# A change to a kernel

A Trainium2 kernel in raw Bass. Each change is traced through the code before it is run; then its result is given, and at the end why.

## The inputs

From the reference program:

~~~python
kernel_name = 'mk_adaln_ffn_d2_seqx_r4_790d44'
~~~

The reference program's inputs, by name, type and shape:

~~~text
x: float32 [4, 512, 512]
fside_BxSxS_0: float32 [4, 512, 512]
cond_512: float32 [4, 128]
L0_cond_w: float32 [512]
L0_cond_u: float32 [512]
L0_ffn_router_scale: float32 [512]
L0_ffn_gate_w: float32 [512, 8]
L0_ffn_gate_up: float32 [8, 512, 1024]
L0_ffn_down: float32 [8, 512, 512]
L0_ffn_per_expert_scale: float32 [8]
L1_cond_w: float32 [512]
L1_cond_u: float32 [512]
L1_ffn_Wg: float32 [512, 8]
L1_ffn_w1: float32 [8, 512, 2048]
L1_ffn_w2: float32 [8, 2048, 512]
~~~

## The kernel

This version passes the check below. Parts that the changes do not touch are left out, as marked.

~~~python
from contextlib import ExitStack, nullcontext
import numpy as np
import concourse.bass as bass
from concourse import mybir
F32 = mybir.dt.float32
F32R = mybir.dt.float32r
BF16 = mybir.dt.bfloat16
I32 = mybir.dt.int32
U32 = mybir.dt.uint32
ALU = mybir.AluOpType
ACT = mybir.ActivationFunctionType
AX = mybir.AxisListType
P = 128
B, T, D = 4, 512, 512
S = B * T
NT = S // P
KD = D // P
TB = T // P
E = 8
NQ = B * KD
F0 = 512
F1 = 2048
CAP = 640
NG = 40
NTAB = NG + 4
ROWS = E * CAP
HROWS = S + P
DW = D + E
HC = 256
NC1 = F1 // HC
W3, W4, WB = 3 * P, 4 * P, CAP - 3 * P
PART = ((0, W4), (W4, WB))
LIM = (W3, W4)
NTX = CAP // P
LAST = (4, 3, 0, 1, 2)
NGRP = E * F1 // P // 4
NCH = 2 * NGRP
LATE = 8
F_LATE = 4 * NGRP - LATE
C_LATE = NCH - LATE // 2
TURNS = ((0, 1), (2, 3), (4,), ())
KJ = 2 * NT
NZ = 3
XRD = 3
NGD = NG - 1
E30 = float(np.exp(np.float64(30.0)))
CLIP = 30.0
assert NG * P == ROWS and 2 * S // P + E - 1 <= NGD
ROUTE_A, ROUTE_B = NT // 2 + 3, NT // 2 + 5
AHEAD = 4
PAIR = 2 * P
ROUTE = ((0, 0, NT), (1, 0, NT // 2), (1, NT // 2, NT))
def static_wait(eng, sem, value):
    if isinstance(value, int) and value <= 0:
        return
    eng.wait_ge(sem, value)
def adaln_moe_kernel(nc, x, x_t, fs_t, params, rowpar, gu, dn, wc, out):
    ctx = ExitStack()
    with ctx:
        def sb(name, shape, dt):
            return ctx.enter_context(nc.sbuf_tensor(name, shape, dt))
        def sem(name):
            return ctx.enter_context(nc.semaphore(name))
        hbuf = [nc.dram_tensor(f"hbuf{l}", (HROWS, DW), F32, kind="Internal").ap() for l in range(2)]
        ek_d = nc.dram_tensor("ek_d", (NQ, P, T), F32, kind="Internal").ap()
        ekv_d = nc.dram_tensor("ekv_d", (NQ, P, T), F32, kind="Internal").ap()
        eu_d = nc.dram_tensor("eu_d", (NQ, P, T), F32, kind="Internal").ap()
        ratio_d = nc.dram_tensor("ratio_d", (NQ, P, TB, P), F32, kind="Internal").ap()
        ident = sb("ident", [P, P], F32)
        tri = sb("tri", [P, P], BF16)
        ones = sb("ones", [P, P], BF16)
        iota_e = sb("iota_e", [P, E], F32)
        iota_m = sb("iota_m", [P, NT], F32)
        iota_t = sb("iota_t", [P, NTAB], F32)
        one8 = sb("one8", [P, E], F32)
        iota_c = sb("iota_c", [P, P], BF16)
        part_i = sb("part_i", [P, 1], I32)
        part = sb("part", [P, 1], F32)
        padrow = sb("padrow", [P, 1], F32)
        jrel = sb("jrel", [P, KJ], F32)
        sloti = sb("sloti", [P, 2, NT], I32)
        hif = sb("hif", [P, 2, NT], F32)
        lof = sb("lof", [P, 2, NT], F32)
        prel = sb("prel", [P, 2, NT], F32)
        idx = [sb(f"idx{l}", [P, NG], I32) for l in range(2)]
        idxt = sb("idxt", [P, NG], F32)
        wd = sb("wd", [P, 2], F32)
        wf = sb("wf", [P, 2, NTX], F32)
        par = sb("par", [P, 5 * KD + 2 * KD * E], F32)
        rowp = sb("rowp", [P, B * P + E], F32)
        w_col = [par[:, 0:KD], par[:, 2 * KD:3 * KD]]
        u_col = [par[:, KD:2 * KD], par[:, 3 * KD:4 * KD]]
        rs_col = par[:, 4 * KD:5 * KD]
        gate = [par[:, 5 * KD + l * KD * E:5 * KD + (l + 1) * KD * E].rearrange("p (k e) -> p k e", k=KD)
                for l in range(2)]
        gate0s = sb("gate0s", [P, KD, E], F32)
        tsum = sb("tsum", [P, B], F32)
        tf = sb("tf", [P, B], F32)
        half = sb("half", [P, B], F32)
        gsc = sb("gsc", [P, B], F32)
        ew = sb("ew", [P, 2, KD], F32)
        dcy = sb("dcy", [P, 2, KD], F32)
        ssq = sb("ssq", [P, NT], F32)
        rms = sb("rms", [P, NT], F32)
# ... lines 105 to 124 left out
        eidi = sb("eidi", [P, NTAB], I32)
        chgi = sb("chgi", [P, NTAB], I32)
        vali = sb("vali", [P, NTAB], I32)
        moref = sb("moref", [P, 3, E + 1], F32)
        more = sb("more", [P, 3, E + 1], I32)
        slotf = sb("slotf", [P, 2, NT], F32)
        over = sb("over", [P, 2, NT], F32)
# ... lines 132 to 139 left out
        h_rows = at(0, "h_rows", [P, NT, D], F32)
        sgT = at(32, "sgT", [P, NQ, T], F32)
        zero = at(64, "zero", [P, DW], F32)
        iota_i = at(66.25, "iota_i", [P, P], I32)
# ... lines 144 to 153 left out
        sqj = at(a_at + 8, "sqj", [P, D], F32)
        dec0 = at(a_at + 10, "dec0", [P, B, KD], F32)
        wgu = at(0, "wgu", [P, 4, KD, 2 * F0], F32R)
        wdn = at(64, "wdn", [P, 4, KD, D], F32R)
        HK = KD // 2
        HALVES = (slice(0, HK), slice(HK, KD))
        def place_of(w, n):
            return w[:, bass.ds(n, 1), :, :].rearrange("p o k f -> p (o k) f")
        wplace = cmp_m[:, :, :].rearrange("p e j -> p (e j)")[:, 0:NTAB].bitcast(I32)
# ... lines 163 to 169 left out
        yb = [at(d_at + 120 + 2 * i, f"yb{i}", [P, D], F32) for i in range(2)]
        rgu = [at(d_at + 124 + 16 * i, f"rgu{i}", [P, KD, 2 * F0], F32) for i in range(2)]
        rdn = [at(d_at + 156 + 8 * i, f"rdn{i}", [P, KD, D], F32) for i in range(2)]
# ... lines 173 to 175 left out
        xin = [at(64 + 2 * i, f"xin{i}", [P, D], F32) for i in range(8)]
        rin = [at(d_at + (172 if i < 8 else 108) + 2 * i, f"rin{i}", [P, D], F32) for i in range(NT)]
        def tables(kb, l):
            return (at(kb, f"ohlo{l}", [P, 2, NT, P], BF16), at(kb + 8, f"ohhi{l}", [P, 2, NT, NG], BF16),
                    at(kb + 10.5, f"idxv{l}", [P, 2, NT, 2, NG], BF16))
        ohlo, ohhi, idxv = zip(tables(d_at + 140, 0), tables(32, 1))
        XTh = at(64, "XTh", [P, 2, KD, CAP], F32R)
        XTl = at(84, "XTl", [P, 2, KD, CAP], F32R)
        hth = [at(kb, f"hth{i}", [P, W4 + WB], F32R) for i, kb in enumerate((112, 115, 20, 23, 32, 35, 38, 41))]
        htl = [at(kb, f"htl{i}", [P, W4 + WB], F32R) for i, kb in enumerate((118, 121, 26, 29, 44, 47, 50, 53))]
        xg = [at(2.0625 * i, f"xg{i}", [P, DW], F32) for i in range(NTX)]
        yo = [at(128 + 2 * i, f"yo{i}", [P, D], F32) for i in range(5)]
# ... lines 188 to 192 left out
        def w1c(w, p):
# ... lines 194 to 197 left out
        def w2_place(c):
            return c % 2 if c < NCH - 2 else 2 + c % 2
        bank = [ctx.enter_context(nc.psum_tensor(f"bank{i}", [P, 512], F32)) for i in range(8)]
# ... lines 201 to 209 left out
        IDXB = [bank[6][:, 128:128 + 2 * NG], bank[0][:, 0:2 * NG]]
# ... lines 211 to 222 left out
        s_zout = sem("zero_filled")
# ... lines 224 to 227 left out
        s_idxp, s_idx = sem("slot_tokens_summed"), sem("slot_tokens")
        s_cw, s_cws = sem("token_weights"), [sem(f"token_weights_stored{l}") for l in range(2)]
        s_const = sem("pool_constants")
# ... lines 231 to 273 left out
        f_xg = [sem(f"F_rows_in{i}") for i in range(NTX)]
        f_w = [sem(f"F_weights_in{i}") for i in range(2)]
        f_wh1, f_wl1 = sem("F_w1_hi"), sem("F_w1_lo")
# ... lines 277 to 281 left out
        f_yo = sem("F_y_added")
# ... lines 283 to 290 left out
        def _(sp):
# ... lines 292 to 311 left out
            def store_h(b):
                sp.wait_ge(s_h, (b + 1) * KD)
                sp.dma_start(hbuf[0][b * T:(b + 1) * T, 0:D].rearrange("(j p) d -> p j d", p=P),
                             h_rows[:, b * TB:(b + 1) * TB, :]).then_inc(s_hs[0], 16)
            load_k(0)
            load_k(1)
            load_x(0)
            load_k(2)
            load_x(1)
            load_k(3)
            for q in range(NQ):
                b, ct = divmod(q, KD)
                store_e(q)
                if q + 4 < NQ:
                    load_k(q + 4)
                if q < 2:
                    load_x(q + 2)
                if q == 2:
                    sp.wait_ge(s_zero, 1)
                    for l in range(2):
                        sp.dma_start(hbuf[l][S:HROWS, :], zero[:, :]).then_inc(s_zout, 16)
                    sp.dma_start(out[S:HROWS, :], zero[:, 0:D]).then_inc(s_zout, 16)
                if ct == 3:
                    copy_x(b)
                    if b >= 1:
                        store_h(b - 1)
            store_h(B - 1)
            def store_cw(l):
                sp.wait_ge(s_cw, l + 1)
                sp.dma_start(hbuf[l][0:S, D:DW].rearrange("(j p) e -> p j e", p=P), prob[:, :, :])\
                  .then_inc(s_cws[l], 16)
            stage_ended(sp, end_c[0])
            half_cols = (slice(0, HK * 2 * F0), slice(HK * 2 * F0, KD * 2 * F0))
            for h in range(2):
                sp.dma_start(rgu[0][:, HALVES[h], :].rearrange("p k f -> p (k f)"), gu[0][:, half_cols[h]])\
                  .then_inc(d_rgu[0][h], 16)
            sp.dma_start(rdn[0][:, :, :].rearrange("p k f -> p (k f)"), dn[0]).then_inc(d_rdn[0], 16)
            store_cw(0)
            for p in range(2):
                sp.wait_ge(s_eko[p], 16 * NQ // 2)
# ... lines 352 to 355 left out
            def load_gu(t, p):
                e = sp.value_load(eidi[0:1, bass.ds(t, 1)], min_val=0, max_val=E - 1)
                c = sp.value_load(chgi[0:1, bass.ds(t, 1)], min_val=0, max_val=1)
                static_wait(sp, d_lgu, 2 * t - 2)
                for h in range(2):
                    sp.dma_start(rgu[p][:, HALVES[h], :].rearrange("p k f -> p (k f)"),
                                 gu[bass.ds(e, 1)].rearrange("o p f -> (o p) f")[:, half_cols[h]], cond=c,
                                 bounds_check="skip_entire_dma").then_inc(d_rgu[p][h], 16)
            def load_dn(t, p):
                e = sp.value_load(eidi[0:1, bass.ds(t, 1)], min_val=0, max_val=E - 1)
                c = sp.value_load(chgi[0:1, bass.ds(t, 1)], min_val=0, max_val=1)
                static_wait(sp, d_ldn, t - 1)
                sp.dma_start(rdn[p][:, :, :].rearrange("p k f -> p (k f)"),
                             dn[bass.ds(e, 1)].rearrange("o p f -> (o p) f"), cond=c,
                             bounds_check="skip_entire_dma").then_inc(d_rdn[p], 16)
# ... lines 371 to 418 left out
            for j in range(NT):
                sp.wait_ge(e_h, j + 1)
                sp.dma_start(hbuf[1][j * P:(j + 1) * P, 0:D], h_rows[:, j, :]).then_inc(s_hs[1], 16)
# ... lines 422 to 428 left out
            with sp.Fori(0, NGRP - 2) as G:
                for p in range(2):
                    load_w(2 * G + 2 + p, 2 * G + 2 + p, p)
            for p in range(2):
                sp.wait_ge(f_wl1, C_LATE + p + 1)
                sp.wait_ge(f_wl2v, p + 1)
                sp.dma_start(wrw[p][:, :], wc[NCH - 2 + p]).then_inc(f_w[p], 16)
# ... lines 436 to 438 left out
            sp.wait_ge(f_yo, 16 * NG)
        @block.gpsimd
        def _(pl):
            g = nc.gpsimd
            g.memset(zero[:, :], 0.0).then_inc(s_zero, 1)
            g.memset(ident[:, :], 0.0).then_inc(s_const, 1)
            g.memset(tri[:, :], 1.0).then_inc(s_const, 1)
            g.memset(ones[:, :], 1.0).then_inc(s_const, 1)
            g.memset(one8[:, :], 1.0).then_inc(s_const, 1)
            g.memset(tick[:, :], 0.0).then_inc(s_const, 1)
            g.iota(iota_i[:, :], [[1, P]], base=0, channel_multiplier=0).then_inc(s_const, 1)
            g.iota(part_i[:, :], [[0, 1]], base=0, channel_multiplier=1).then_inc(s_const, 1)
            pl.wait_ge(s_const, 7)
            g.affine_select(out=ident[:, :], in_=ident[:, :], compare_op=ALU.not_equal, fill=1.0, base=0,
                            pattern=[[-1, P]], channel_multiplier=1).then_inc(s_const, 1)
            g.affine_select(out=tri[:, :], in_=tri[:, :], compare_op=ALU.is_gt, fill=0.0, base=0,
                            pattern=[[1, P]], channel_multiplier=-1).then_inc(s_const, 1)
            g.tensor_copy(iota_t[:, :], iota_i[:, 0:NTAB]).then_inc(s_const, 1)
            g.tensor_copy(iota_c[:, :], iota_i[:, :]).then_inc(s_const, 1)
            g.tensor_copy(part[:, :], part_i[:, :]).then_inc(s_const, 1)
            pl.wait_ge(s_const, 12)
            g.tensor_copy(iota_e[:, :], iota_t[:, 0:E]).then_inc(s_const, 1)
            g.tensor_scalar(iota_m[:, :], iota_t[:, 0:NT], float(P), None, ALU.mult).then_inc(s_const, 1)
            g.tensor_scalar(padrow[:, :], part[:, :], float(S), None, ALU.add).then_inc(s_const, 1)
            for k in range(2):
                g.tensor_scalar(jrel[:, k * NT:(k + 1) * NT], iota_t[:, 0:NT], float(-NT), None, ALU.add)\
                 .then_inc(s_const, 1)
            def carry_wait(c):
                g.tensor_tensor(tick[0:1, c:c + 1], tick[0:1, 0:1], tick[0:1, 0:1], ALU.add)
            def bonus(q):
                p = q % 2
                pl.wait_ge(s_e1, q + 1)
                static_wait(pl, s_db, q - 1)
                static_wait(pl, s_eko[p], 16 * (q // 2))
                g.tensor_scalar(cA["ek"][:, p, :], cA["e1"][:, p, :], E30, None, ALU.min).then_inc(s_ek, 1)
                static_wait(pl, s_nb, q - 1)
                static_wait(pl, s_kvo[p], 16 * (q // 2))
                pl.wait_ge(s_ek, q + 1)
                g.tensor_tensor(cA["ekv"][:, p, :], cA["ek"][:, p, :], cA["kT"][:, q % 4, :], ALU.mult)\
                 .then_inc(s_ekv, 1)
                pl.wait_ge(s_e20, q + 1)
                g.tensor_scalar(cA["e20"][:, q % 4, :], cA["e20"][:, q % 4, :], E30, None, ALU.min).then_inc(s_e2c, 1)
                static_wait(pl, s_np, q - 3)
                pl.wait_ge(s_e2c, q + 1)
                g.tensor_tensor(cA["e2k"][:, q % 4, :], cA["e20"][:, q % 4, :], cA["kT"][:, q % 4, :], ALU.mult)\
                 .then_inc(s_e2k, 1)
            def inverse_check(q):
                pl.wait_ge(s_r0, q + 1)
                static_wait(pl, s_rat, q - 1)
                g.tensor_tensor(cA["t"][:, q % 2, :], cA["dm"][:, q % 2, :], cA["r0"][:, q % 2, :], ALU.mult)\
# ... lines 489 to 494 left out
            def shifted(n, j0, j1):
                js, nj = slice(j0, j1), j1 - j0
# ... lines 497 to 500 left out
            def token_terms(n):
                l, j0, j1 = ROUTE[n]
                js, nj = slice(j0, j1), j1 - j0
                for k in range(2):
                    rel = jrel[:, k * NT + j0:k * NT + j1]
                    pl.wait_ge(s_hi, 2 * n + k + 1)
                    g.tensor_tensor(idxv[l][:, k, js, 0, :], ohhi[l][:, k, js, :],
                                    rel.unsqueeze(2).to_broadcast([P, nj, NG]), ALU.mult)
                    g.tensor_tensor(idxv[l][:, k, js, 1, :], ohhi[l][:, k, js, :],
                                    prel[:, k, js].unsqueeze(2).to_broadcast([P, nj, NG]), ALU.mult).then_inc(s_iv, 1)
            stage_ended(pl, end_c[0])
            pl.wait_ge(s_sq, NT)
            g.tensor_scalar(rstd[:, :], ssq[:, :], 1.0 / D, 1e-6, ALU.mult, ALU.add).then_inc(s_ms, 1)
# ... lines 514 to 516 left out
            g.tensor_tensor(ex9[:, :, :], ex9[:, :, :], rms[:, :].unsqueeze(2).to_broadcast([P, NT, E + 1]), ALU.mult)\
             .then_inc(s_lx, 1)
            pl.wait_ge(s_ex, 3)
            g.tensor_tensor(prob[:, :, :], ex9[:, :, 0:E], rsm[:, :].unsqueeze(2).to_broadcast([P, NT, E]), ALU.mult)\
             .then_inc(s_ex, 1)
            pl.wait_ge(s_ex, 4)
            g.tensor_tensor(prob[:, :, :], prob[:, :, :],
                            rowp[:, B * P:B * P + E].unsqueeze(1).to_broadcast([P, NT, E]), ALU.mult).then_inc(s_cw, 1)
            token_terms(0)
            pl.wait_ge(s_zout, 16 * NZ)
            pl.wait_ge(s_hs[0], 16 * B)
            pl.wait_ge(s_cws[0], 16)
            pl.wait_ge(s_idx, 1)
            def gather_d(t):
# ... lines 531 to 533 left out
                g.indirect_dma_start(xr[n][:, :], None, hbuf[0][:, :],
                                     bass.IndirectOffsetOnAxis(idx[0][:, t:t + 1], 0),
                                     bounds_check=HROWS - 1, oob_is_err=False).then_inc(d_xr[n], 16)
            def scatter_d(t):
# ... lines 538 to 540 left out
                g.indirect_dma_start(out[:, :], bass.IndirectOffsetOnAxis(idx[0][:, t:t + 1], 0), yb[t % 2][:, :], None,
                                     bounds_check=HROWS - 1, oob_is_err=True, compute_op=ALU.add).then_inc(d_yo, 16)
# ... lines 543 to 549 left out
            for t in range(NGD):
# ... lines 551 to 559 left out
                else:
                    if cond:
                        pl.wait_ge(c_nb, i)
                        g.tensor_tensor(cD["nf"][:, :], cD["nf"][:, :], cD["nb"][:, :], ALU.add).then_inc(c_s1, 1)
                    scatter_d(t - 1)
                    if cond:
                        pl.wait_ge(c_db, i)
                        g.tensor_tensor(cD["df"][:, :], cD["df"][:, :], cD["db"][:, :], ALU.add).then_inc(c_s2, 1)
                        pl.wait_ge(c_dd, i)
                        pl.wait_ge(c_s2, i)
                        g.tensor_tensor(cD["df"][:, :], cD["df"][:, :], cD["dd"][:, :], ALU.add).then_inc(c_den, 1)
                    if cond:
                        g.tensor_tensor(cD["e21"][:, :], cD["dd"][:, :], cD["kT"][:, :], ALU.mult).then_inc(c_dv, 1)
                        pl.wait_ge(c_dv, i)
                        pl.wait_ge(c_s1, i)
                        static_wait(pl, c_rat, i - 1)
                        g.tensor_tensor(cD["num"][:, :], cD["nf"][:, :], cD["e21"][:, :], ALU.add).then_inc(c_num, 1)
            scatter_d(NGD - 1)
            pl.wait_ge(d_yo, 16 * NGD)
            stage_ended(pl, end_d)
            def gather_f(e):
                for j in range(NTX):
                    if e >= 1:
                        pl.wait_ge(f_xl, NTX * (e - 1) + j + 1)
                    g.indirect_dma_start(xg[j][:, :], None, hbuf[1][:, :],
                                         bass.IndirectOffsetOnAxis(idx[1][:, NTX * e + j:NTX * e + j + 1], 0),
                                         bounds_check=HROWS - 1, oob_is_err=False).then_inc(f_xg[j], 16)
# ... lines 587 to 593 stand in the diff
            def lo_w(half_of, wh_sem, wl_sem, c, p):
                pl.wait_ge(wh_sem, c + 1)
                g.tensor_tensor(half_of(wcl, p), half_of(wrw, p), half_of(wch, p).bitcast(F32), ALU.subtract)\
                 .then_inc(wl_sem, 1)
            lo_w(w1c, f_wh1, f_wl1, 0, 0)
            lo_w(w2c, f_wh2, f_wl2, 0, 0)
            token_terms(1)
            shifted(1, 0, NT // 2)
            shifted(2, NT // 2, NT)
            pl.wait_ge(s_ex, 7)
            g.tensor_tensor(prob[:, :, :], ex9[:, :, 0:E], rsm[:, :].unsqueeze(2).to_broadcast([P, NT, E]), ALU.mult)\
             .then_inc(s_cw, 1)
            token_terms(2)
            pl.wait_ge(s_hs[1], 16 * NT)
            pl.wait_ge(s_cws[1], 16)
            pl.wait_ge(s_idx, 2)
            gather_f(0)
            lo_w(w1c, f_wh1, f_wl1, 1, 1)
            for G in range(NGRP):
                e, g4 = divmod(G, NGRP // E)
                if g4 == 0 and e + 1 < E:
                    gather_f(e + 1)
                added = range(4 * g4, min(4 * g4 + 4, NTX)) if e >= 1 else ()
                if 2 * G + 1 < C_LATE:
                    lo_w(w2c, f_wh2, f_wl2, 2 * G + 1, 1)
                for j in added[0:1]:
                    scatter_f(e - 1, j)
                if 2 * G + 2 < NCH:
                    lo_w(w1c, f_wh1, f_wl1, 2 * G + 2, 0)
                for j in added[1:2]:
                    scatter_f(e - 1, j)
                if 2 * G + 2 < C_LATE:
                    lo_w(w2c, f_wh2, f_wl2, 2 * G + 2, 0)
                for j in added[2:3]:
                    scatter_f(e - 1, j)
                if 2 * G + 3 < NCH:
                    lo_w(w1c, f_wh1, f_wl1, 2 * G + 3, 1)
                for j in added[3:4]:
                    scatter_f(e - 1, j)
            for n, j in enumerate(LAST):
                scatter_f(E - 1, j, n)
            pl.wait_ge(f_yo, 16 * NG)
            stage_ended(pl, end_f)
        @block.scalar
        def _(act):
            s = nc.scalar
            act.wait_ge(s_vset, 3)
            s.activation(tf[:, :], tsum[:, :], ACT.Sigmoid).then_inc(s_aset, 1)
            act.wait_ge(s_par, 32)
# ... lines 643 to 693 left out
            act.wait_ge(s_const, 8)
# ... lines 695 to 724 left out
            def hi_gu(t, p, n_in, h):
                c = act.value_load(chgi[0:1, bass.ds(t, 1)], min_val=0, max_val=1)
# ... lines 727 to 731 left out
                with act.If(c):
                    n = act.value_load(wplace[0:1, bass.ds(t, 1)], min_val=0, max_val=2)
                    s.activation(place_of(wgu, n)[:, HALVES[h], :], rgu[p][:, HALVES[h], :], ACT.Copy)
                s.activation(tick[0:1, 2 + 9 * h:3 + 9 * h], tick[0:1, 0:1], ACT.Copy).then_inc(d_hgu, 1)
            def hi_dn(t, p, n_in):
                c = act.value_load(chgi[0:1, bass.ds(t, 1)], min_val=0, max_val=1)
# ... lines 738 to 741 left out
                with act.If(c):
                    n = act.value_load(wplace[0:1, bass.ds(t, 1)], min_val=0, max_val=2)
# ... lines 744 to 800 left out
            def hi_w(half_of, wh_sem, c, p, n_in):
                act.wait_ge(f_w[p % 2], 16 * n_in)
                s.activation(half_of(wch, p), half_of(wrw, p % 2), ACT.Copy).then_inc(wh_sem, 1)
            for j in range(NT):
# ... lines 805 to 809 left out
                if j == 6:
                    hi_w(w1c, f_wh1, 0, 0, 1)
                if j == 7:
                    hi_w(w2c, f_wh2, 0, 0, 1)
# ... lines 814 to 831 left out
            for st in range(NTX):
                hi_xg(st, 0, slice(st * P, (st + 1) * P), TXS[st % 2])
            act.wait_ge(s_hs[1], 16 * NT)
            hi_w(w1c, f_wh1, 1, 1, 1)
            hi_h(0)
            for G in range(NGRP):
                e, g = divmod(G, 4)
                for q in range(4):
                    f = 4 * G + q
                    turns = TURNS[q] if g == 3 and e + 1 < E else ()
                    for j in turns[0:1]:
                        hi_xg(NTX * (e + 1) + j, 1 - e % 2, slice(j * P, (j + 1) * P), TXF)
                    if f + 1 < 4 * NGRP:
                        hi_h(f + 1)
                    for j in turns[1:2]:
                        hi_xg(NTX * (e + 1) + j, 1 - e % 2, slice(j * P, (j + 1) * P), TXF)
                    if q == 0:
                        hi_w(w2c, f_wh2, 2 * G + 1, w2_place(2 * G + 1), G + 1)
                    if q == 1 and 2 * G + 2 < NCH:
                        hi_w(w1c, f_wh1, 2 * G + 2, 0, G + 2)
                    if q == 2 and 2 * G + 2 < NCH:
                        hi_w(w2c, f_wh2, 2 * G + 2, w2_place(2 * G + 2), G + 2)
                    if q == 3 and 2 * G + 3 < NCH:
                        hi_w(w1c, f_wh1, 2 * G + 3, 1, G + 2)
                if g == 3:
                    static_wait(act, f_yo, 16 * NTX * e)
                    for n, j in enumerate(range(NTX) if e + 1 < E else LAST):
                        act.wait_ge(f_y, 4 * G + 4 if e + 1 < E else F_LATE + 1 + n)
                        s.activation(yo[j][:, :], bank[j][:, :], ACT.Copy,
                                     scale=wf[:, e % 2, j:j + 1]).then_inc(f_ye, 1)
            stage_ended(act, end_f)
        @block.tensor
        def _(pe):
            m = nc.tensor
            def turn_rows(bank_, rows, np_=P, width=P):
                for k in range(KD):
                    last = m.transpose(bank_[:, k * width:(k + 1) * width], rows(k), ident[0:np_, 0:np_])
                return last
            def turn_h(j):
                static_wait(pe, s_hte, j - 1)
                turn_rows(HTB[j % 2], lambda k: h_rows[:, j, k * P:(k + 1) * P]).then_inc(s_ht, 1)
# ... lines 873 to 886 left out
            pe.wait_ge(s_const, 17)
# ... lines 888 to 923 left out
            def ranks(n):
                l, j0, j1 = ROUTE[n]
# ... lines 926 to 928 left out
                m.matmul(RK[:, j0 * E:j1 * E], tri[:, :], msk[:, j0:j1, :].rearrange("p j e -> p (j e)"),
                         start=True, stop=False, skip_group_check=True)
                for j in range(j1 - 1):
                    c = max(j + 1, j0)
                    last = m.matmul(RK[:, c * E:j1 * E].rearrange("p (j e) -> p j e", e=E), ones[:, :],
                                    msk[:, j:j + 1, :].to_broadcast([P, j1 - c, E]),
                                    start=False, stop=(j == j1 - 2), skip_group_check=True)
                last.then_inc(s_rk, 1)
                if l == 1 and j1 == NT:
                    totals()
            def slot_tokens(n):
                l, j0, j1 = ROUTE[n]
                for k in range(2):
                    pe.wait_ge(s_oh, 2 * n + k + 1)
                    pe.wait_ge(s_iv, 2 * n + k + 1)
                    for j in range(j0, j1):
                        last = m.matmul(IDXB[l], ohlo[l][:, k, j, :],
                                        idxv[l][:, k, j, :, :].rearrange("p n g -> p (n g)"),
                                        start=(j0 == 0 and k == 0 and j == 0), stop=(j1 == NT and k == 1 and j == NT - 1),
                                        skip_group_check=True)
                if j1 == NT:
# ... lines 950 to 981 left out
            def down(t, p, n):
# ... lines 983 to 985 left out
                terms = list(products(p, ath, atl, place_of(wdn, n), place_of(wdn, n + 1), (YD,), D))
# ... lines 987 to 993 left out
            def place_now(t):
                return pe.value_load(wplace[0:1, bass.ds(t, 1)], min_val=0, max_val=2)
            def some_rows(t):
                if t >= NGD - 2 * S // P:
                    return nullcontext()
                return pe.If(pe.value_load(vali[0:1, bass.ds(t, 1)], min_val=0, max_val=1))
# ... lines 1000 to 1033 left out
            def hidden_part(bank_, sub, wp, xp, c, n):
                for k in range(KD):
                    for i, (w, a) in enumerate(((wch, XTh), (wch, XTl), (wcl, XTh))):
                        last = m.matmul(bank_[:, 0:n], w1c(w, wp)[:, k, sub * P:(sub + 1) * P],
# ... lines 1038 to 1108 left out
            def row_counts(e):
                return [pe.value_load(more[0:1, n, bass.ds(e, 1)], min_val=0, max_val=1) for n in range(3)]
            pe.wait_ge(s_more, 1)
            counts0 = row_counts(0)
            for st in range(NTX):
                turn_xg(st, st, 1, TXS[st % 2], st - 1)
            def hidden_first(four, five, not_four):
                pe.wait_ge(f_wl1, 1)
                hidden_part(bank[5], 0, 0, 0, 0, W3)
                pe.wait_ge(f_xl, NTX)
# ... lines 1119 to 1125 left out
            def stage_f(e, g, last, now, after):
                G, ep = 4 * e + g, e % 2
                for q in range(4):
                    f = 4 * G + q
                    turns = TURNS[q] if last and after else ()
                    for j in turns[0:1]:
                        turn_xg(j, j, e + 2, TXF, NTX * (e + 1) + j)
                    if q == 1:
                        pe.wait_ge(f_wl1, 2 * G + 2)
                    if q == 3 and (after or not last):
                        pe.wait_ge(f_wl1, 2 * G + 3)
                    ahead = last and q == 3
                    if ahead and after:
                        pe.wait_ge(f_xl, NTX * (e + 2))
# ... lines 1140 to 1142 left out
                    for j in turns[1:2]:
                        turn_xg(j, j, e + 2, TXF, NTX * (e + 1) + j)
                    if q == 0:
                        pe.wait_ge(f_wl2, 2 * G + 1)
                    if q == 2:
                        pe.wait_ge(f_wl2, 2 * G + 2)
# ... lines 1149 to 1163 left out
        def _(dve):
# ... lines 1165 to 1168 left out
            v.tensor_reduce(tsum[:, :], rowp[:, 0:B * P].rearrange("p (b t) -> p b t", b=B), AX.X, ALU.add)\
             .then_inc(s_vset, 1)
            dve.wait_ge(s_aset, 1)
            v.tensor_scalar(half[:, :], tf[:, :], 0.5, 0.5, ALU.mult, ALU.add).then_inc(s_vset, 1)
            v.tensor_scalar(gsc[:, :], tf[:, :], -0.2, -0.8, ALU.mult, ALU.add).then_inc(s_vset, 1)
            dve.wait_ge(s_aset, 4)
            dve.wait_ge(s_vset, 5)
            v.tensor_tensor(dec0[:, :, :], dcy[:, 0, :].unsqueeze(1).to_broadcast([P, B, KD]),
                            half[:, :].unsqueeze(2).to_broadcast([P, B, KD]), ALU.mult).then_inc(s_vset, 1)
            for l in range(2):
                for b in range(B):
                    v.tensor_scalar(dec[:, l, b, :], dcy[:, l, :], half[:, b:b + 1], None, ALU.mult)\
                     .then_inc(s_vset, 1)
            for k in range(KD):
                v.tensor_scalar(gate0s[:, k, :], gate[0][:, k, :], rs_col[:, k:k + 1], float(D) ** -0.5,
                                ALU.mult, ALU.mult).then_inc(s_vset, 1)
            dve.wait_ge(s_vset, 18)
            def scan(dst, src, d, reverse):
                st = slice(None, None, -1) if reverse else slice(None)
                return v.tensor_tensor_scan(dst[:, st], d.to_broadcast([P, T]), src[:, st], 0.0,
                                            ALU.mult, ALU.add)
# ... lines 1190 to 1204 left out
            def num_inverse(q):
                dve.wait_ge(s_np, q + 1)
                dve.wait_ge(s_r0, q + 1)
                v.tensor_tensor(NUM[q % 2][:, :], NUM[q % 2][:, :], cA["r0"][:, q % 2, :], ALU.mult).then_inc(s_a, 1)
            def ratio_a(q):
                dve.wait_ge(s_a, q + 1)
                dve.wait_ge(s_t, q + 1)
                v.scalar_tensor_tensor(NUM[q % 2][:, :], cA["t"][:, q % 2, :], 2.0, NUM[q % 2][:, :],
                                       ALU.subtract, ALU.mult).then_inc(s_rat, 1)
            def h_made(q):
# ... lines 1215 to 1217 left out
                v.scalar_tensor_tensor(cA["hT"][:, q % 4, :], NUM[q % 2][:, :], gsc[:, q // KD:q // KD + 1],
                                       sgT[:, q, :], ALU.mult, ALU.mult).then_inc(s_hT, 1)
            steps = [0]
            def link(ins):
                steps[0] += 1
                ins.then_inc(s_vr, 1)
                dve.wait_ge(s_vr, steps[0])
            def over_e(a):
                return a.unsqueeze(2).to_broadcast([P, a.shape[1], E])
            def pick(l, j0, j1):
                js = slice(j0, j1)
                dve.wait_ge(s_lg, (j1 // TB) * KD if l == 0 else NQ + j1)
                lg = logits_of(l, j0)[:, j0 * E:j1 * E].rearrange("p (j e) -> p j e", e=E)
                link(v.tensor_copy(lgs[:, js, :], lg))
                for j in range(j0, j1):
                    last = v.max(top[:, j, :], lgs[:, j, :])
                link(last)
                for j in range(j0, j1):
                    last = v.max_index(tix[:, j, :], top[:, j, :], lgs[:, j, :])
                link(last)
            def masks(n):
                l, j0, j1 = ROUTE[n]
                js, nj = slice(j0, j1), j1 - j0
                link(v.tensor_copy(tixf[:, js, :], tix[:, js, 0:2]))
# ... lines 1242 to 1244 left out
                link(last)
                v.tensor_tensor(msk[:, js, :], oh[:, 0, js, :], oh[:, 1, js, :], ALU.add).then_inc(s_mk, 1)
            def place(n):
                l, j0, j1 = ROUTE[n]
                js = slice(j0, j1)
                rank = RK[:, j0 * E:j1 * E].rearrange("p (j e) -> p j e", e=E)
                if l == 0:
                    dve.wait_ge(s_tot, 1)
                    link(v.tensor_tensor(cmp_m[:, :, :], TOT[:, 0:E].unsqueeze(2).to_broadcast([P, E, NT]),
                                         iota_m[:, :].unsqueeze(1).to_broadcast([P, E, NT]), ALU.is_gt))
                    link(v.tensor_reduce(ntile[:, :], cmp_m[:, :, :], AX.X, ALU.add))
                    link(v.tensor_tensor_scan(suf[:, ::-1], one8[:, :], ntile[:, ::-1], 0.0, ALU.mult, ALU.add))
                    link(v.tensor_scalar(base[:, :], suf[:, :], float(-P), float(NGD * P), ALU.mult, ALU.add))
                    dve.wait_ge(s_rk, n + 1)
                    link(v.tensor_tensor(pos[:, :, :], rank, base[:, :].unsqueeze(1).to_broadcast([P, NT, E]), ALU.add))
# ... lines 1260 to 1262 left out
                for k in range(2):
                    last = v.tensor_tensor(tmp8[:, k, js, :], oh[:, k, js, :], rank, ALU.mult)
                link(last)
                link(v.tensor_reduce(slotf[:, :, js], tmp8[:, :, js, :], AX.X, ALU.add))
                if l == 1:
                    link(v.tensor_scalar(over[:, :, js], slotf[:, :, js], float(CAP), float(ROWS), ALU.is_ge, ALU.mult))
                    for k in range(2):
                        last = v.scalar_tensor_tensor(slotf[:, k, js], tixf[:, js, k], float(CAP), slotf[:, k, js],
                                                      ALU.mult, ALU.add)
                    link(last)
                    link(v.tensor_tensor(slotf[:, :, js], slotf[:, :, js], over[:, :, js], ALU.add))
            def tile_tables():
                link(v.scalar_tensor_tensor(ends[:, :], suf[:, :], -1.0, ntile[:, :], ALU.mult, ALU.add))
                link(v.tensor_scalar(ends[:, :], ends[:, :], float(NGD), None, ALU.add))
                link(v.tensor_scalar(first[:, :], suf[:, 0:1], -1.0, float(NGD), ALU.mult, ALU.add))
                link(v.tensor_tensor(cmp_t[:, :, :], ends[:, :].unsqueeze(1).to_broadcast([P, NTAB, E]),
                                     iota_t[:, :].unsqueeze(2).to_broadcast([P, NTAB, E]), ALU.is_le))
                link(v.tensor_reduce(eidf[:, :], cmp_t[:, :, :], AX.X, ALU.add))
                sign = cmp_t[:, :, 0:3]
                link(v.tensor_scalar(eidf[:, :], eidf[:, :], float(E - 1), None, ALU.min))
                v.tensor_copy(eidi[:, :], eidf[:, :]).then_inc(s_tab, 1)
                link(v.memset(chgi[:, :], 1))
                v.tensor_tensor(chgi[:, 1:NG], eidf[:, 1:NG], eidf[:, 0:NG - 1], ALU.not_equal).then_inc(s_tab, 1)
                link(v.memset(sign[:, :, :], 0.0))
                link(v.tensor_tensor(sign[:, 1:NG, 0], eidf[:, 1:NG], eidf[:, 0:NG - 1], ALU.not_equal))
                link(v.tensor_scalar(sign[:, :, 0], sign[:, :, 0], -2.0, 1.0, ALU.mult, ALU.add))
                link(v.tensor_tensor_scan(sign[:, :, 2], sign[:, :, 0], sign[:, :, 1], 1.0, ALU.mult, ALU.add))
                v.tensor_scalar(wplace, sign[:, :, 2], 1.0, None, ALU.add).then_inc(s_tab, 1)
                v.tensor_tensor(vali[:, :], iota_t[:, :], first[:, 0:1].to_broadcast([P, NTAB]), ALU.is_ge)\
                 .then_inc(s_tab, 1)
                v.memset(chgi[:, NGD:NTAB], 0).then_inc(s_tab, 1)
            def expert_sizes():
                dve.wait_ge(s_tot, 2)
                link(v.memset(moref[:, :, :], 0.0))
                for n in range(2):
                    last = v.tensor_scalar(moref[:, n, 0:E], TOT[:, 0:E], float(LIM[n]), None, ALU.is_gt)
                link(last)
                link(v.tensor_tensor(moref[:, 0, :], moref[:, 0, :], moref[:, 1, :], ALU.subtract))
                link(v.tensor_scalar(moref[:, 2, :], moref[:, 0, :], -1.0, 1.0, ALU.mult, ALU.add))
                v.tensor_copy(more[:, :, :], moref[:, :, :]).then_inc(s_more, 1)
            def one_hots(n, row=iota_c):
                l, j0, j1 = ROUTE[n]
                js, nj = slice(j0, j1), j1 - j0
                link(v.tensor_copy(sloti[:, :, js], slotf[:, :, js]))
                link(v.tensor_scalar(sloti[:, :, js], sloti[:, :, js], 7, None, ALU.arith_shift_right))
                link(v.tensor_copy(hif[:, :, js], sloti[:, :, js]))
                link(v.scalar_tensor_tensor(lof[:, :, js], hif[:, :, js], float(-P), slotf[:, :, js],
                                            ALU.mult, ALU.add))
                v.tensor_scalar(prel[:, :, js], lof[:, :, js], -1.0, part[:, 0:1], ALU.mult, ALU.add)
                for k in range(2):
                    v.tensor_tensor(ohhi[l][:, k, js, :], hif[:, k, js].unsqueeze(2).to_broadcast([P, nj, NG]),
                                    row[:, 0:NG].unsqueeze(1).to_broadcast([P, nj, NG]), ALU.is_equal)\
                     .then_inc(s_hi, 1)
                for k in range(2):
                    v.tensor_tensor(ohlo[l][:, k, js, :], lof[:, k, js].unsqueeze(2).to_broadcast([P, nj, P]),
                                    row[:, 0:P].unsqueeze(1).to_broadcast([P, nj, P]), ALU.is_equal)\
                     .then_inc(s_oh, 1)
            def tokens_of_slots(l):
                dve.wait_ge(s_idxp, l + 1)
                link(v.tensor_scalar(idxt[:, :], IDXB[l][:, 0:NG], float(P), padrow[:, 0:1], ALU.mult, ALU.add))
                v.tensor_tensor(idx[l][:, :], idxt[:, :], IDXB[l][:, NG:2 * NG], ALU.add).then_inc(s_idx, 1)
            for n in range(NQ + 2):
                if n < NQ:
                    num_scan(n, "nf", False, s_nf)
                if n >= 2:
                    num_inverse(n - 2)
                if n < NQ:
                    num_scan(n, "nb", True, s_nb)
                if n == NQ:
                    pick(0, 0, TB)
                if 1 <= n <= NQ:
                    bound_a(n - 1)
                if n < NQ:
                    den_scan(n, "df", False, s_df)
                if n >= 2:
                    ratio_a(n - 2)
                if n < NQ:
                    den_scan(n, "db", True, s_db)
                if n >= 2:
# ... lines 1342 to 1350 left out
            def lo_gu(t, p, half):
                c = dve.value_load(chgi[0:1, bass.ds(t, 1)], min_val=0, max_val=1)
# ... lines 1353 to 1356 left out
                with dve.If(c):
                    n = dve.value_load(wplace[0:1, bass.ds(t, 1)], min_val=0, max_val=2)
# ... lines 1359 to 1361 left out
            def lo_dn(t, p):
                c = dve.value_load(chgi[0:1, bass.ds(t, 1)], min_val=0, max_val=1)
# ... lines 1364 to 1366 left out
                with dve.If(c):
                    n = dve.value_load(wplace[0:1, bass.ds(t, 1)], min_val=0, max_val=2)
# ... lines 1369 to 1371 left out
            def lo_x(t, p):
                dve.wait_ge(d_xh, t + 1)
                ex = dve.value_load(eidi[0:1, bass.ds(t, 1)], min_val=0, max_val=E - 1)
                v.tensor_copy(wd[:, p:p + 1], xr[t % XRD][:, bass.ds(ex + D, 1)])
# ... lines 1376 to 1382 left out
            def scans_num(q):
                d = dec[:, 1, :, :].rearrange("p b c -> p (b c)")[:, bass.ds(q, 1)]
# ... lines 1385 to 1387 left out
            def scans_den(q):
                d = dec[:, 1, :, :].rearrange("p b c -> p (b c)")[:, bass.ds(q, 1)]
# ... lines 1390 to 1399 left out
            def ratio1(q):
# ... lines 1401 to 1403 left out
                v.scalar_tensor_tensor(cD["rat"][:, :], cD["num"][:, :], -1.0, INV[:, :],
                                       ALU.mult, ALU.mult).then_inc(c_rat, 1)
# ... lines 1406 to 1411 left out
            for t in range(NGD):
# ... lines 1413 to 1418 left out
                v.scalar_tensor_tensor(ga[:, :], ga[:, :], wd[:, p:p + 1], UP[:, :], ALU.mult, ALU.mult)\
# ... lines 1420 to 1440 left out
            def h1(j):
                dve.wait_ge(e_sg, j + 1)
                dve.wait_ge(e_r[j // 8], 16 * 8)
                v.scalar_tensor_tensor(h_rows[:, j, :], xin[j % 8][:, :], gsc[:, j // TB:j // TB + 1],
                                       rin[j][:, :], ALU.mult, ALU.mult).then_inc(e_h, 1)
# ... lines 1446 to 1455 left out
            link(v.tensor_copy(ROWC, iota_c[:, :]))
            place(2)
            dve.wait_ge(s_ex, 5)
            v.tensor_reduce(sm[:, :], ex9[:, :, 0:E], AX.X, ALU.add).then_inc(s_sm, 1)
# ... lines 1460 to 1464 left out
            def lo_xg(st, par_next, cols, txb):
                dve.wait_ge(f_xh, st + 1)
                ex, j = divmod(st, NTX)
                v.tensor_copy(wf[:, ex % 2, j:j + 1], xg[j][:, D + ex:D + ex + 1])
# ... lines 1469 to 1481 left out
            for st in range(NTX):
                lo_xg(st, 0, slice(st * P, (st + 1) * P), TXS[st % 2])
            lo_h(0)
            for G in range(NGRP):
                e, g = divmod(G, 4)
                for q in range(4):
                    f = 4 * G + q
                    turns = TURNS[q] if g == 3 and e + 1 < E else ()
                    for j in turns[0:1]:
                        lo_xg(NTX * (e + 1) + j, 1 - e % 2, slice(j * P, (j + 1) * P), TXF)
                    if f + 1 < 4 * NGRP:
                        lo_h(f + 1)
                    for j in turns[1:2]:
                        lo_xg(NTX * (e + 1) + j, 1 - e % 2, slice(j * P, (j + 1) * P), TXF)
                    c = 2 * G + 1 + q // 2
                    if q in (0, 2) and C_LATE <= c < NCH:
                        lo_late(c)
                if g == 3 and e + 1 < E:
                    for j in range(NTX):
                        dve.wait_ge(f_ye, NTX * e + j + 1)
                        v.memset(bank[j][:, :], 0.0).then_inc(f_yz, 1)
            stage_ended(dve, end_f)
def kernel(x, fside_BxSxS_0, cond_512, L0_cond_w, L0_cond_u, L0_ffn_router_scale, L0_ffn_gate_w,
# ... lines 1505 to 1515 left out
    w1 = np.asarray(L1_ffn_w1).reshape(E, KD, P, NC1, HC).transpose(0, 3, 2, 1, 4).reshape(E * NC1, P, KD * HC)
    w2 = blocks(np.asarray(L1_ffn_w2).reshape(E * NC1, HC, D), HC // P)
    arrays = {
        "x": np.asarray(x).reshape(NT, P, D),
        "x_t": np.asarray(x).transpose(0, 2, 1).reshape(NQ, P, T),
        "fs_t": np.asarray(fside_BxSxS_0).transpose(0, 2, 1).reshape(NQ, P, T),
        "params": np.concatenate([cols(L0_cond_w), cols(L0_cond_u), cols(L1_cond_w), cols(L1_cond_u),
                                  cols(L0_ffn_router_scale), gates(L0_ffn_gate_w), gates(L1_ffn_Wg)], axis=1),
        "rowpar": np.concatenate([np.asarray(cond_512).reshape(-1), np.asarray(L0_ffn_per_expert_scale)]),
        "gu": blocks(L0_ffn_gate_up, KD),
        "dn": blocks(L0_ffn_down, KD),
        "wc": np.concatenate([w1, w2], axis=2),
    }
    arrays = {n: np.ascontiguousarray(a) for n, a in arrays.items()}
    nc = bacc.Bacc("TRN2", target_bir_lowering=False, num_devices=1)
    args = [nc.dram_tensor(n, a.shape, mybir.dt.from_np(a.dtype), kind="ExternalInput").ap()
            for n, a in arrays.items()]
    out = nc.dram_tensor("out", (HROWS, D), F32, kind="ExternalOutput").ap()
    adaln_moe_kernel(nc, *args, out)
    r = run_bass_kernel_spmd(nc, [arrays], core_ids=[0])
    return r.results[0]["out"][:S].reshape(B, T, D)
~~~

## The check

Each version is built for the chip and then run in the instruction-level simulator with its race detector on. The run must end, and the outputs must be finite and agree with the reference within bounds. A version can fail by a data race, a semaphore race, a deadlock, NaN or inf, wrong values, a read of memory that it has not written, or a refusal by the build. The simulator fills memory that was never written with NaN and refuses most reads of bytes that still belong to an earlier tile. The race detector takes semaphore waits and drains, with what follows from them, as order. Queue order serves between TensorE's matmuls and transposes, except in the row-tile case below; on another engine it does not order a compute instruction's write after an earlier compute instruction's read, whatever the distance. It also counts as data races, when nothing orders them, two engines on one PSUM bank and 32-partition quadrant, reads included; two matmuls from different row tiles of one tiling mode into one bank and quadrant; and two Pool instructions in which different Q7 cores both read or both write the same 16 partitions, the cores being counted from each operand's start partition. A wait on an engine's compute instruction covers its earlier compute instructions. Most reads of SBUF or PSUM bytes last written under another tensor's name are refused, padding included.

## Change 1, to the kernel above

~~~diff
--- before.py
+++ after.py
@@ -587,7 +587,7 @@
             def scatter_f(e, j, n=None):
                 t = NTX * e + j
                 n = t if n is None else NTX * e + n
-                static_wait(pl, f_yo, 16 * n)
+                static_wait(pl, f_yo, 16 * NTX * e)
                 pl.wait_ge(f_ye, n + 1)
                 g.indirect_dma_start(out[:, :], bass.IndirectOffsetOnAxis(idx[1][:, t:t + 1], 0), yo[j][:, :], None,
                                      bounds_check=HROWS - 1, oob_is_err=True, compute_op=ALU.add).then_inc(f_yo, 16)
~~~

### Trace

1. The single hunk is in `scatter_f(e, j, n=None)`. The wait before each accumulating store goes from `static_wait(pl, f_yo, 16 * n)` to `static_wait(pl, f_yo, 16 * NTX * e)`. It touches semaphore `f_yo`, and through it the order of the scatters into DRAM `out` and the reads of `yo[j]`. The wait on `f_ye`, the index column `idx[1][:, t:t + 1]` and the increment of 16 stay.

2. Values by hand, with NTX = 5.
 - e = 0: waits were 0, 16, 32, 48, 64; all five are now 0, and `static_wait` returns at once for `value <= 0`.
 - e = 3: waits were 240, 256, 272, 288, 304; all are now 240.
 - e = 7 with `LAST = (4, 3, 0, 1, 2)`: waits were 560 to 624; all are now 560.

 So an expert's first scatter still waits for every earlier expert, while its other four no longer wait for their siblings.

3. Can `f_yo` reach a threshold through the wrong increments? Before expert e's first scatter is issued, exactly 5e scatters have been issued, giving at most 80e, so 80e means that all of them landed. Repeats of that wait for the other four are already met by then. ACT's `static_wait(act, f_yo, 16 * NTX * e)` comes before its `f_ye` increments for expert e, and expert e's first scatter waits for `f_ye` at 5e + 1, so nothing of expert e can fill that count. The final waits use `16 * NG` = 640 = 40 scatters. No deadlock or ambiguous wait appears.

4. Can `yo[j]` be overwritten while a scatter reads it? ACT writes `yo[j]` for expert e only after 80e, which covers all five reads by expert e - 1. Within one expert the five buffers differ. This closes on ACT's printed wait.

5. Do sibling scatters overlap in `out`? Each is `indirect_dma_start(out[:, :], ..., compute_op=ALU.add)`, an accumulate. For real tokens, one expert's slots hold different tokens, because a token's two choices from `max_index` are different experts. Rows 0 to 2047 therefore do not repeat among the five tiles.

6. What do empty slots hold? `tokens_of_slots` makes `idxt = IDXB * P + padrow`, where `padrow` is `part + S`, then adds the second half of IDXB. An empty slot has zero in both sums, so its index is 2048 + p. The address depends only on partition p and not on the tile. Two tiles of one expert with an empty slot at the same p therefore both accumulate into row S + p.

7. Does that happen? There are 2 * 2048 = 4096 assignments over 8 experts, a mean of 512, with CAP = 640. Slots are filled by rank from `e * CAP`. An expert with, say, 500 tokens leaves p = 116..127 empty in tile 3 and all of tile 4 empty, so rows 2164..2175 are touched by both scatters. Any expert below 512 gives such an overlap, and unless the counts are exactly equal one is below the mean. `bounds_check=HROWS - 1` = 2175 admits these rows, so they are not skipped.

8. Does anything else order those two scatters? For e - 1 < 7, scatters j = 0..3 are issued at g4 = 0 and j = 4 at g4 = 1. Between them stand `lo_w` waits on `f_wh1` and `f_wh2`, raised by ACT. ACT's next `f_yo` wait comes at g == 3, after both. For e = 7 the scatters run consecutively, with only `f_ye` waits and the already met `f_yo` wait for 560 between them, and ACT raises `f_ye` from bank reads without waiting for a scatter of that expert.

9. Does the Pool queue order them? The Trainium skill's DMA page says that two DMAs through the same engine are not ordered and that only the completion semaphore orders them. It also warns that an accumulate reads its destination and writes later, so another accumulate landing in between is lost. The dropped wait was that order. If the checker counts the whole of `out[:, :]` for an indirect store, every sibling pair conflicts as well.

10. Would values go wrong? The host takes `[:S]`, so the pad rows are discarded, and the real rows are disjoint within an expert. The result could stay right, which leaves the race as the visible fault.

11. Weighing: semaphore counts, `yo` reuse and real rows hold. The unordered read-modify-writes of pad rows S + p by sibling scatters exist on every schedule, first among the scatters of an expert that leaves matching slots empty, or already at e = 0 if the whole tensor is counted. The forecast is a data race on DRAM `out`. The remaining doubt is whether the detector tracks accumulate against accumulate.

Verdict before the run: it fails with a data race (chance of passing: 17 in 100).

### Result

The version failed with a data race.

~~~text
RaceCondition: Single-core race (core 0)
READ(out) without proper synchronization with prior op WRITE(out) that updates F_y_added to 224, but this READ only waited on F_y_added >= 160. Both are SDMA packets (numbered per (queue, engine) ring, over the whole run, in the order their producers registered them): prior is packet #116 on SWDGE queue 0 (qPoolDynamic) engine 6; current is packet #117 on SWDGE queue 0 (qPoolDynamic) engine 6: same ring (engine 6), but no packet from #116 up to (not including) #117 carries DMB, and a bit on the later packet itself orders nothing before it. Remedy: DMB on the earlier packet (or one between them [cut]
Prior Instruction I-4415 :  PL DMACopy out=[dt.float32@out_set:[[512, 2176], [1, 512]]] in=[dt.float32@yo3_160_set:[[512, 128], [1, 512]], dt.int32@idx1_set+13:[[40, 128], [1, 1]], R[Pool_val_2175_4413]] queue=qPoolDynamic mode=Copy oob_is_err=True cce_op=AluOpType.add single_packet=False ant_dge_precooked=False  update:S[F_y_added]+=16
Current Instruction I-4422 :  PL DMACopy out=[dt.float32@out_set:[[512, 2176], [1, 512]]] in=[dt.float32@yo4_161_set:[[512, 128], [1, 512]], dt.int32@idx1_set+14:[[40, 128], [1, 1]], R[Pool_val_2175_4420]] queue=qPoolDynamic mode=Copy oob_is_err=True cce_op=AluOpType.add single_packet=False ant_dge_precooked=False  update:S[F_y_added]+=16
~~~

## Trying a fix

Steps 6 and 7 found this fault. The prior op, `idx1` column 13 from `yo3`, raises `F_y_added` to 224; column 14, from `yo4`, waited only for 160. Both belong to expert 2. The remedy text is cut. Repair: give every empty slot its own row.

~~~diff
--- before.py
+++ after.py
@@ -25,5 +25,5 @@
 NTAB = NG + 4
 ROWS = E * CAP
-HROWS = S + P
+HROWS = S + ROWS
 DW = D + E
 HC = 256
@@ -330,6 +330,8 @@
                     sp.wait_ge(s_zero, 1)
                     for l in range(2):
-                        sp.dma_start(hbuf[l][S:HROWS, :], zero[:, :]).then_inc(s_zout, 16)
-                    sp.dma_start(out[S:HROWS, :], zero[:, 0:D]).then_inc(s_zout, 16)
+                        sp.dma_start(hbuf[l][S:HROWS, :].rearrange("(n p) d -> p n d", p=P),
+                                     zero[:, :].unsqueeze(1).to_broadcast([P, NG, DW])).then_inc(s_zout, 16)
+                    sp.dma_start(out[S:HROWS, :].rearrange("(n p) d -> p n d", p=P),
+                                 zero[:, 0:D].unsqueeze(1).to_broadcast([P, NG, D])).then_inc(s_zout, 16)
                 if ct == 3:
                     copy_x(b)
@@ -1320,5 +1322,8 @@
             def tokens_of_slots(l):
                 dve.wait_ge(s_idxp, l + 1)
-                link(v.tensor_scalar(idxt[:, :], IDXB[l][:, 0:NG], float(P), padrow[:, 0:1], ALU.mult, ALU.add))
+                link(v.scalar_tensor_tensor(idxt[:, :], IDXB[l][:, 0:NG], 0.0, iota_t[:, 0:NG],
+                                            ALU.is_equal, ALU.mult))
+                link(v.tensor_tensor(idxt[:, :], idxt[:, :], IDXB[l][:, 0:NG], ALU.add))
+                link(v.tensor_scalar(idxt[:, :], idxt[:, :], float(P), padrow[:, 0:1], ALU.mult, ALU.add))
                 v.tensor_tensor(idx[l][:, :], idxt[:, :], IDXB[l][:, NG:2 * NG], ALU.add).then_inc(s_idx, 1)
             for n in range(NQ + 2):
~~~

A real slot has a first sum from -16 to -1 and keeps its index. An empty one has 0 and gets S + p + 128 * column, at most 7167, so sibling scatters share no row whatever the counts. The three fills still give `16 * NZ`. Risks are the broadcast fills, a left-out use of `HROWS`, a left-out wait on `s_vr`, and a detector that counts all of `out`; expert 0 raising no report speaks against the last. Chance of passing: 77 in 100.

The patched version passed the check.

The pass confirms that siblings with separate pad rows need no wait on each other, and that the detector does not count all of `out`; the patched version was not run on a chip. It cures the fault and keeps the whole relaxed wait. It gives up memory and zero-fill traffic: 5120 pad rows instead of 128 in three DRAM tensors, and layer 0's index tables change too, though this fault did not need that.

## Why change 1 failed

The deciding rule is in the Trainium skill's DMA page: one ring does not order two accumulates, and the completion semaphore does. Before the change, `16 * n` supplied that order.

On a chip an addition to a shared row can be lost, as the DMA page says. The printed code discards those rows with `[:S]`, and real tokens do not repeat within an expert, so the returned output should be unharmed (not run).

The trace in hindsight. Steps 6, 7 and 9 decided it, and they hold.

The result settles the doubt in step 11: the detector does check one accumulate against another. The first report, at expert 2 and not at e = 0, already spoke against the whole-tensor reading in steps 9 and 11, and the patched version's pass rules it out, since its siblings are still unordered. Likely experts 0 and 1 each fill tile 3. Step 10's unharmed output was not run, because the check of the failing version stopped at the race.

To carry over. When a completion wait between accumulating indirect DMAs is relaxed, check the indices of empty slots as well as real ones: a dummy row shared by two tiles is a read-modify-write that still needs the semaphore.
